# A change to a kernel

A Trainium2 kernel in Tile for eight cores. Each change is traced through the code before it is run; then its result is given, and at the end why.

## The inputs

From the reference program:

~~~python
kernel_name = 'mk_xattn_ffn_d1_seqx_r4_a789c2'
~~~

The reference program's inputs, by name, type and shape, before any split over the cores:

~~~text
x: bfloat16 [4, 512, 256]
ctx_1024: bfloat16 [4, 512, 256]
L0_xattn_Wq: bfloat16 [256, 256]
L0_xattn_bq: bfloat16 [256]
L0_xattn_Wo: bfloat16 [256, 256]
L0_xattn_bo: bfloat16 [256]
L0_ffn_gate_w: bfloat16 [8, 256]
L0_ffn_gate_b: bfloat16 [8]
L0_ffn_w1: bfloat16 [8, 256, 352]
L0_ffn_b1: bfloat16 [8, 352]
L0_ffn_w3: bfloat16 [8, 256, 352]
L0_ffn_b3: bfloat16 [8, 352]
L0_ffn_w2: bfloat16 [8, 352, 256]
L0_ffn_b2: bfloat16 [8, 256]
L0_ffn_sw1: bfloat16 [256, 352]
L0_ffn_sb1: bfloat16 [352]
L0_ffn_sw3: bfloat16 [256, 352]
L0_ffn_sb3: bfloat16 [352]
L0_ffn_sw2: bfloat16 [352, 256]
L0_ffn_sb2: bfloat16 [256]
~~~

## The kernel

This version passes the check below.

~~~python
from concourse import mybir
import concourse.bass as bass
from concourse.masks import make_identity
BF = mybir.dt.bfloat16
F32 = mybir.dt.float32
U32 = mybir.dt.uint32
I32 = mybir.dt.int32
AF = mybir.ActivationFunctionType
OP = mybir.AluOpType
AX = mybir.AxisListType
ENG = mybir.EngineType
EPS = 1e-5
NCH = 25
WARM = 5
GROUPS = [list(range(8))]
QLIM, KSCALE = 160.0, 0.4375
def input_shard_spec():
    return {
        "x": (("core_a", "core_b"), "hbm", None),
        "ctx_1024": (("core_a", "core_b"), None, None),
    }
def nosync(tc, a, b, why):
    tc.add_manual_dep(
        a.ins, b.ins.name,
        mybir.DependencyInfo(mybir.DependencyClass.NoSync, mybir.DependencyReason.DATA),
        reason=why,
    )
def kernel(tc, ins, outs):
    nc = tc.nc
    x, ctx = ins["x"], ins["ctx_1024"]
    Wq, bq, Wo, bo = (ins["L0_xattn_" + n] for n in ("Wq", "bq", "Wo", "bo"))
    P = {n: ins["L0_ffn_" + n] for n in ("gate_w", "gate_b", "w1", "b1", "w3", "b3", "w2", "b2", "sw1", "sb1", "sw3", "sb3", "sw2", "sb2")}
    out = outs[0]
    with (
        tc.sbuf_pool(name="cst", bufs=1) as cst,
        tc.sbuf_pool(name="wrk", bufs=2) as wrk,
        tc.psum_pool(name="ps", bufs=1) as ps,
    ):
        def T(shape, dt, name, pool=cst, **k):
            return pool.tile(shape, dt, name=name, **k)
        def SC(dt=F32):
            return scores.tile([128, 1024 if dt == F32 else 2048], dt, name="sc", tag="sc", bufs=2)
        def LB():
            return hidden.tile([128, 512], F32, name="lb", tag="lb", bufs=4)
        def FB(dt=F32):
            return ps.tile([128, 512 if dt == F32 else 1024], dt, name="fb", tag="fb", bufs=2)
        def MB(dt=F32):
            return ps.tile([128, 512 if dt == F32 else 1024], dt, name="mb", tag="mb", bufs=1)
        def OB(dt=F32):
            return ps.tile([128, 512 if dt == F32 else 1024], dt, name="ob", tag="ob", bufs=1)
        xs = T([128, 2, 256], BF, "xs")
        cx = T([128, 4, 256], BF, "cx")
        wq = T([128, 2, 256], BF, "wq")
        wo = T([128, 2, 256], BF, "wo")
        rq = T([2, 128], BF, "rq")
        rows = T([64, 128], BF, "rows")
        bob = T([128, 256], BF, "bob")
        gbb = T([128, 8], BF, "gbb")
        gw = T([8, 256], BF, "gw")
        b2a = T([128, 256], BF, "b2a")
        nc.scalar.dma_start(out=xs[:], in_=x[0].rearrange("(j p) d -> p j d", p=128))
        nc.sync.dma_start(out=cx[:], in_=ctx[0].rearrange("(j p) d -> p j d", p=128))
        nc.sync.dma_start(out=wq[:], in_=Wq[:, :].rearrange("(k p) d -> p k d", p=128))
        nc.sync.dma_start(out=rq[:], in_=bq[:].rearrange("(k p) -> k p", p=128))
        nc.scalar.preload_act_table_set("natural_log_exp_and_others")
        ident = T([128, 128], BF, "ident")
        make_identity(nc, ident[:])
        zero = T([128, 512], BF, "zero")
        nc.vector.memset(zero[:], 0.0)
        epst = T([128, 1], F32, "epst")
        nc.vector.memset(epst[:], EPS)
        mask = T([128, 8, 128], BF, "mask")
        nc.vector.memset(mask[:], 1.0)
        for hs in (0, 4):
            m = mask[:, hs:hs + 4, :]
            nc.gpsimd.affine_select(out=m, in_=m, compare_op=OP.is_ge, fill=0.0, base=-16 * hs,
                                    pattern=[[-16, 4], [0, 128]], channel_multiplier=1)
            nc.gpsimd.affine_select(out=m, in_=m, compare_op=OP.is_ge, fill=0.0, base=16 * hs + 15,
                                    pattern=[[16, 4], [0, 128]], channel_multiplier=-1)
        vaug = T([128, 4, 16, 17], BF, "vaug")
        nc.vector.memset(vaug[:, :, :, 16:17], 1.0)
        nc.vector.memset(rows[:], 0.0)
        nc.vector.memset(b2a[:], 0.0)
        ones = T([128, 1], BF, "ones")
        nc.vector.memset(ones[:], 1.0)
        iota8 = T([128, 8], F32, "iota8")
        nc.gpsimd.iota(iota8[:], pattern=[[1, 8]], base=0, channel_multiplier=0, allow_small_or_imprecise_dtypes=True)
        w1 = T([128, 2, 3168], BF, "w1")
        w3 = T([128, 2, 3168], BF, "w3")
        w2 = T([128, NCH, 256], BF, "w2")
        nc.sync.dma_start(out=wo[:], in_=Wo[:, :].rearrange("(k p) d -> p k d", p=128))
        nc.sync.dma_start(out=bob[:], in_=bo[:].partition_broadcast(128))
        nc.sync.dma_start(out=gw[:], in_=P["gate_w"][:, :])
        for w, src in ((w1, "sw1"), (w3, "sw3")):
            nc.sync.dma_start(out=w[:, :, 2816:3168], in_=P[src][:, :].rearrange("(k p) h -> p k h", p=128))
        nc.sync.dma_start(out=rows[2:24, :], in_=P["b1"][:, :].flatten().rearrange("(c p) -> c p", p=128))
        nc.sync.dma_start(out=rows[24:26, :], in_=P["sb1"][0:256].rearrange("(c p) -> c p", p=128))
        nc.sync.dma_start(out=rows[26:27, 0:96], in_=P["sb1"][256:352].rearrange("(c p) -> c p", p=96))
        nc.sync.dma_start(out=rows[27:49, :], in_=P["b3"][:, :].flatten().rearrange("(c p) -> c p", p=128))
        nc.sync.dma_start(out=rows[49:51, :], in_=P["sb3"][0:256].rearrange("(c p) -> c p", p=128))
        nc.sync.dma_start(out=rows[51:52, 0:96], in_=P["sb3"][256:352].rearrange("(c p) -> c p", p=96))
        nc.sync.dma_start(out=gbb[:], in_=P["gate_b"][:].partition_broadcast(128))
        for e0 in (0, 2, 4, 6):
            for w, src in ((w1, "w1"), (w3, "w3")):
                for k in range(2):
                    nc.sync.dma_start(
                        out=w[:, k, e0 * 352:(e0 + 2) * 352].rearrange("p (e h) -> p e h", e=2),
                        in_=P[src][e0:e0 + 2, k * 128:(k + 1) * 128, :].rearrange("e p h -> p e h"),
                    )
        nc.sync.dma_start(out=w2[:, 22:24, :], in_=P["sw2"][0:256, :].rearrange("(c p) d -> p c d", p=128))
        nc.sync.dma_start(out=w2[0:96, 24, :], in_=P["sw2"][256:352, :])
        nc.sync.dma_start(out=b2a[0:8, :], in_=P["b2"][:, :])
        nc.sync.dma_start(out=b2a[8:9, :], in_=P["sb2"][:].unsqueeze(0))
        w2f = P["w2"][:, :, :].rearrange("e h d -> (e h) d")
        for a, b in ((0, 11), (11, 22)):
            nc.sync.dma_start(out=w2[:, a:b, :], in_=w2f[a * 128:b * 128, :].rearrange("(c p) d -> p c d", p=128))
        st = T([128, 2, 6], F32, "st")
        mv = T([128, 2, 2], F32, "mv")
        rstd = T([128, 2], F32, "rstd")
        xn = T([128, 2, 256], BF, "xn")
        xnT = [T([128, 2, 128], BF, f"xnT{j}") for j in range(2)]
        QT = [[T([128, 128], BF, f"QT{j}{c}") for c in range(2)] for j in range(2)]
        KT = [T([128, 512], BF, f"KT{c}") for c in range(2)]
        bqb = T([128, 2], BF, "bqb")
        bq32 = T([128, 2], F32, "bq32")
        Qb = [[[T([128, 4, 128], BF, f"Qb{j}{c}{h}") for h in range(2)] for c in range(2)] for j in range(2)]
        ctT = [T([128, 512], BF, f"ctT{k}") for k in range(2)]
        sqK = [T([128, 512], BF, f"sqK{c}") for c in range(2)]
        sqQ = [[T([128, 128], BF, f"sqQ{j}{c}") for c in range(2)] for j in range(2)]
        indK = T([128, 8], BF, "indK")
        gm = T([128, 1], F32, "gm")
        gf = T([128, 1], BF, "gf")
        gi = T([1, 1], I32, "gi")
        cB = T([128, 256], F32, "cB")
        xr = T([128, 2, 256], F32, "xr")
        U = [T([128, NCH, 128], BF, f"U{j}") for j in range(2)]
        H = [T([128, NCH, 128], BF, f"H{j}") for j in range(2)]
        rwp = [T([128, 128], BF, f"rwp{j}") for j in range(2)]
        x2 = [T([128, 256], F32, f"x2{j}") for j in range(2)]
        x2T = [T([128, 2, 128], BF, f"x2T{j}") for j in range(2)]
        rw = [T([128, 8], F32, f"rw{j}") for j in range(2)]
        rwT = [T([128, 128], BF, f"rwT{j}") for j in range(2)]
        biasT = T([128, 64], F32, "biasT")
        gwT = T([128, 2, 8], BF, "gwT")
        for j in range(2):
            nc.gpsimd.memset(U[j][:, 24, :], 0.0)
            nc.gpsimd.memset(rwp[j][:], 0.0)
            nc.gpsimd.memset(rwp[j][:, 8:9], 1.0)
        def xstats(j):
            nc.vector.bn_stats(st[:, j, :], xs[:, j, :])
        def xaggr(j):
            nc.vector.bn_aggr(mv[:, j, :], st[:, j, :])
        def xrstd(j):
            nc.scalar.activation(rstd[:, j:j + 1], mv[:, j, 1:2], AF.Ln, bias=epst[:])
            nc.scalar.activation(rstd[:, j:j + 1], rstd[:, j:j + 1], AF.Exp, scale=-0.5)
        def xnorm(j):
            nc.vector.tensor_scalar(xn[:, j, :], xs[:, j, :], mv[:, j, 0:1], rstd[:, j:j + 1], OP.subtract, OP.mult)
        def xtrans(j, bank=MB):
            p = bank(BF)
            for k in range(2):
                nc.tensor.transpose(p[:, k * 128:(k + 1) * 128], xn[:, j, k * 128:(k + 1) * 128], ident[:])
            nc.vector.tensor_copy(xnT[j][:].rearrange("p k t -> p (k t)"), p[:, 0:256])
        def qproj(j, c, pool):
            q = pool()
            for k in range(2):
                nc.tensor.matmul(q[:, 0:128], wq[:, k, c * 128:(c + 1) * 128], xnT[j][:, k, :], start=k == 0, stop=k == 1)
            nc.vector.tensor_scalar(QT[j][c][:], q[:, 0:128], bq32[:, c:c + 1], None, OP.add)
        def qmask(j, c, h, eng):
            eng.tensor_tensor(Qb[j][c][h][:], QT[j][c][:].unsqueeze(1).to_broadcast([128, 4, 128]),
                              mask[:, 4 * h:4 * h + 4, :], OP.mult)
        def kproj(c):
            kp = FB()
            for k in range(2):
                nc.tensor.matmul(kp[:], wq[:, k, c * 128:(c + 1) * 128], ctT[k][:], start=k == 0, stop=k == 1)
            return kp
        def vproj(t2, eng):
            vp = FB()
            for t in (2 * t2, 2 * t2 + 1):
                for k in range(2):
                    nc.tensor.matmul(vp[:, (t % 2) * 256:(t % 2) * 256 + 256], ctT[k][:, t * 128:(t + 1) * 128], wq[:, k, :], start=k == 0, stop=k == 1)
            (eng.copy if eng is nc.scalar else eng.tensor_copy)(
                vaug[:, 2 * t2:2 * t2 + 2, :, 0:16], vp[:].rearrange("p (t h d) -> p t h d", t=2, d=16))
        def gwt(bank):
            rps = bank(BF)
            for k in range(2):
                nc.tensor.transpose(rps[:, 8 * k:8 + 8 * k], gw[:, k * 128:(k + 1) * 128], ident[0:8, 0:8])
            nc.vector.tensor_copy(gwT[:], rps[:, 0:16].rearrange("p (k e) -> p k e", k=2))
        def biast(bank):
            rps = bank(BF)
            nc.tensor.transpose(rps[:, 0:64], rows[:], ident[0:64, 0:64])
            nc.vector.tensor_copy(biasT[:], rps[:, 0:64])
        def residual(bank):
            cbp = bank()
            for c in range(2):
                nc.tensor.matmul(cbp[:, 0:256], bqb[:, c:c + 1].to_broadcast([128, 128]), wo[:, c, :], start=c == 0, stop=c == 1)
            nc.vector.tensor_tensor(cB[:], cbp[:, 0:256], bob[:], OP.add)
            for j in range(2):
                nc.gpsimd.tensor_tensor(xr[:, j, :], xs[:, j, :], cB[:], OP.add)
        def guard_squares():
            for c in range(2):
                nc.vector.tensor_tensor(sqK[c][:], KT[c][:], KT[c][:], OP.mult)
                for j in range(2):
                    nc.vector.tensor_tensor(sqQ[j][c][:], QT[j][c][:], QT[j][c][:], OP.mult)
        def guard_flag(bank):
            gp = bank()
            for c in range(2):
                for t in range(4):
                    i = c * 4 + t
                    nc.tensor.matmul(gp[:, i * 8:(i + 1) * 8], sqK[c][:, t * 128:(t + 1) * 128], indK[:], start=True, stop=True)
                for j in range(2):
                    i = 8 + c * 2 + j
                    nc.tensor.matmul(gp[:, i * 8:(i + 1) * 8], sqQ[j][c][:], mask[:, :, 0], start=True, stop=True)
            nc.vector.tensor_reduce(gm[:], gp[:, 0:96], AX.X, OP.max)
            nc.vector.tensor_scalar(gf[:], gm[:], QLIM, None, OP.is_gt)
        def guard_sum(bank):
            gp = bank()
            nc.tensor.matmul(gp[0:1, 0:1], gf[:], ones[:], start=True, stop=True)
            nc.vector.tensor_copy(gi[:], gp[0:1, 0:1])
        att = {}
        def S(k):
            j, s, p2 = k // 8, (k % 8) // 2, k % 2
            c, h = s // 2, s % 2
            sc = SC()
            for i in range(2):
                t = 2 * p2 + i
                nc.tensor.matmul(sc[:, i * 512:(i + 1) * 512], KT[c][:, t * 128:(t + 1) * 128],
                                 Qb[j][c][h][:].rearrange("p h q -> p (h q)"), start=True, stop=True)
            att[k] = sc
        def E(k):
            j, s, p2 = k // 8, (k % 8) // 2, k % 2
            if p2 == 0:
                att["pt", j, s] = T([128, 4, 512], BF, "pt", wrk)
            pt = att["pt", j, s]
            nc.scalar.activation(pt[:, 2 * p2:2 * p2 + 2, :], att.pop(k)[:].rearrange("p (t n) -> p t n", t=2), AF.Exp, scale=0.25)
        def PV(k):
            j, s = k // 8, (k % 8) // 2
            if s == 0:
                att["o", j] = OB()
            ov = att["o", j][:, 0:272].rearrange("p (h d) -> p h d", d=17)
            pt = att.pop(("pt", j, s))
            for h in range(4):
                for t in range(4):
                    nc.tensor.matmul(ov[:, 4 * s + h, :], pt[:, t, h * 128:(h + 1) * 128], vaug[:, t, 4 * s + h, :],
                                     start=t == 0, stop=t == 3)
        def normalise(at, o):
            ov = o[:, 0:272].rearrange("p (h d) -> p h d", d=17)
            rs = T([128, 16], F32, "rs", wrk)
            nc.vector.reciprocal(rs[:], ov[:, :, 16])
            nc.vector.tensor_tensor(at[:].rearrange("p (h d) -> p h d", d=16), ov[:, :, 0:16],
                                    rs[:].unsqueeze(2).to_broadcast([128, 16, 16]), OP.mult)
        def finish_attention(j):
            at = att["at", j] = T([128, 256], BF, "at", wrk)
            normalise(at, att["o", j])
            with tc.If(unsafe > 0, preferred_fallthrough_block=False):
                o = OB()
                ov = o[:, 0:272].rearrange("p (h d) -> p h d", d=17)
                for h in range(16):
                    s = MB()
                    nc.tensor.matmul(s[:], Qb[j][h // 8][h // 4 % 2][:, h % 4, :], KT[h // 8][:], start=True, stop=True)
                    mx = T([128, 1], F32, "mx", wrk)
                    pn = T([128, 512], BF, "pn", wrk)
                    pT = T([128, 4, 128], BF, "pT", wrk)
                    nc.vector.tensor_reduce(mx[:], s[:], AX.X, OP.max)
                    nc.vector.tensor_scalar(mx[:], mx[:], -0.25, None, OP.mult)
                    nc.scalar.activation(pn[:], s[:], AF.Exp, bias=mx[:], scale=0.25)
                    tp = MB(BF)
                    for t in range(4):
                        nc.tensor.transpose(tp[:, t * 128:(t + 1) * 128], pn[:, t * 128:(t + 1) * 128], ident[:])
                    nc.vector.tensor_copy(pT[:].rearrange("p t q -> p (t q)"), tp[:, 0:512])
                    for t in range(4):
                        nc.tensor.matmul(ov[:, h, :], pT[:, t, :], vaug[:, t, h, :], start=t == 0, stop=t == 3)
                normalise(at, o)
        def mid(j):
            def turn(dst, src):
                tp = MB(BF)
                for k in range(2):
                    nc.tensor.transpose(tp[:, k * 128:(k + 1) * 128], src[:, k * 128:(k + 1) * 128], ident[:])
                nc.vector.tensor_copy(dst[:].rearrange("p k t -> p (k t)"), tp[:, 0:256])
            at = att["at", j]
            aT = T([128, 2, 128], BF, "aT", wrk)
            turn(aT, at)
            yield "aT"
            op = MB()
            for k in range(2):
                nc.tensor.matmul(op[:, 0:256], aT[:, k, :], wo[:, k, :], start=k == 0, stop=k == 1)
            nc.vector.tensor_tensor(x2[j][:], op[:, 0:256], xr[:, j, :], OP.add)
            s2 = T([128, 6], F32, "s2", wrk)
            m2 = T([128, 2], F32, "m2", wrk)
            r2 = T([128, 1], F32, "r2", wrk)
            nc.vector.bn_stats(s2[:], x2[j][:])
            nc.vector.bn_aggr(m2[:], s2[:])
            yield "x2"
            nc.scalar.activation(r2[:], m2[:, 1:2], AF.Ln, bias=epst[:])
            nc.scalar.activation(r2[:], r2[:], AF.Exp, scale=-0.5)
            yield "r2"
            x2n = T([128, 256], BF, "x2n", wrk)
            nc.vector.tensor_scalar(x2n[:], x2[j][:], m2[:, 0:1], r2[:], OP.subtract, OP.mult)
            xf = T([128, 256], F32, "xf", wrk)
            xl = T([128, 256], BF, "xl", wrk)
            xlT = T([128, 2, 128], BF, "xlT", wrk)
            nc.gpsimd.tensor_scalar(xf[:], x2[j][:], m2[:, 0:1], r2[:], OP.subtract, OP.mult)
            nc.gpsimd.tensor_tensor(xl[:], xf[:], x2n[:], OP.subtract)
            yield "x2n"
            turn(x2T[j], x2n)
            yield "x2T"
            turn(xlT, xl)
            yield "xlT"
            lg = MB()
            for n, (v, k) in enumerate([(v, k) for v in (x2T[j], xlT) for k in range(2)]):
                nc.tensor.matmul(lg[:, 0:8], v[:, k, :], gwT[:, k, :], start=n == 0, stop=n == 3)
            nm = T([128, 1], F32, "nm", wrk)
            ex = T([128, 8], F32, "ex", wrk)
            se = T([128, 1], F32, "se", wrk)
            sm = T([128, 8], F32, "sm", wrk)
            bi = T([128, 8], F32, "bi", wrk)
            t8 = T([128, 8], F32, "t8", wrk)
            i8 = T([128, 8], U32, "i8", wrk)
            f2 = T([128, 2], F32, "f2", wrk)
            r0 = T([128, 8], F32, "r0", wrk)
            nc.vector.tensor_reduce(nm[:], lg[:, 0:8], AX.X, OP.max, negate=True)
            yield "logits"
            att["exp", j] = nc.scalar.activation(ex[:], lg[:, 0:8], AF.Exp, bias=nm[:], accum_out=se[:])
            yield "ex"
            nc.vector.reciprocal(se[:], se[:])
            yield
            nc.vector.tensor_scalar(sm[:], ex[:], se[:], None, OP.mult)
            yield
            nc.vector.tensor_tensor(bi[:], sm[:], gbb[:], OP.add)
            yield
            nc.vector.max(t8[:], bi[:])
            yield
            nc.vector.max_index(i8[:], t8[:], bi[:])
            yield
            nc.vector.tensor_copy(f2[:], i8[:, 0:2])
            yield
            nc.vector.scalar_tensor_tensor(r0[:], iota8[:], f2[:, 0:1], sm[:], OP.is_equal, OP.mult)
            nc.vector.scalar_tensor_tensor(rw[j][:], iota8[:], f2[:, 1:2], sm[:], OP.is_equal, OP.mult)
            yield
            nc.vector.tensor_tensor(rw[j][:], rw[j][:], r0[:], OP.add)
            yield
            nc.vector.tensor_copy(rwp[j][:, 0:8], rw[j][:])
            yield
            tp = MB(BF)
            nc.tensor.transpose(tp[:, 0:128], rwp[j][:], ident[:])
            nc.vector.tensor_copy(rwT[j][:], tp[:, 0:128])
            yield "rw"
        tails = []
        class Unit:
            def __init__(self, j, cs):
                self.j, self.cs = j, [(i, c, 96 if c == 24 else 128) for i, c in enumerate(cs)]
            def mm(self, bank):
                self.b, self.a = bank(), bank()
                for wt, f in ((w3, self.b), (w1, self.a)):
                    for i, c, m in self.cs:
                        for k in range(2):
                            nc.tensor.matmul(f[0:m, i * 128:(i + 1) * 128], wt[:, k, c * 128:c * 128 + m],
                                             x2T[self.j][:, k, :], start=k == 0, stop=k == 1)
            def bias(self, eng):
                self.tb = []
                for i, c, m in self.cs:
                    tb = T([128, 128], BF, "tb", wrk, bufs=14)
                    self.tb.append(tb)
                    b, b3c = self.b[0:m, i * 128:(i + 1) * 128], biasT[0:m, 27 + c:28 + c]
                    if eng == "act":
                        nc.scalar.activation(tb[0:m, :], b, AF.Identity, bias=b3c)
                    else:
                        nc.vector.tensor_scalar(tb[0:m, :], b, b3c, None, OP.add)
            def prod(self):
                for i, c, m in self.cs:
                    nc.vector.scalar_tensor_tensor(U[self.j][0:m, c, :], self.a[0:m, i * 128:(i + 1) * 128], biasT[0:m, 2 + c:3 + c],
                                                   self.tb[i][0:m, :], OP.add, OP.mult)
                    while tails and next(tails[0], "end") == "end":
                        tails.pop(0)
        def silu(j, c0, c1):
            a = nc.scalar.activation(H[j][:, c0:c1, :], U[j][:, c0:c1, :], AF.Silu)
            nosync(tc, a, att["exp", 1], "silu table after the exps")
        cuts = {352 * e // 128: (352 * e % 128, i) for i, e in enumerate((1, 2, 3, 5, 6, 7))}
        w2lo = T([128, 6, 256], BF, "w2lo")
        w2hi = T([128, 6, 256], BF, "w2hi")
        def split_w2():
            for c, (r, i) in cuts.items():
                nc.gpsimd.affine_select(out=w2lo[:, i, :], in_=w2[:, c, :], compare_op=OP.is_ge, fill=0.0,
                                        base=r - 1, pattern=[[0, 256]], channel_multiplier=-1)
                nc.gpsimd.affine_select(out=w2hi[:, i, :], in_=w2[:, c, :], compare_op=OP.is_ge, fill=0.0,
                                        base=-r, pattern=[[0, 256]], channel_multiplier=1)
        fin = [T([128, 256], BF, f"fin{j}") for j in range(2)]
        def layer2(j, banks):
            z = MB()
            for c in (22, 23, 24):
                m = 96 if c == 24 else 128
                nc.tensor.matmul(z[:, 0:256], H[j][0:m, c, :], w2[0:m, c, :], start=c == 22, stop=False)
            nc.tensor.matmul(z[:, 0:256], rwT[j][:], b2a[:], start=False, stop=True)
            acc = T([128, 256], F32, "acc", wrk)
            nc.vector.tensor_tensor(acc[:], z[:, 0:256], x2[j][:], OP.add)
            yield
            for e in range(8):
                oe = banks[e % len(banks)]()
                lo, hi = 352 * e, 352 * (e + 1)
                parts = []
                for c in range(lo // 128, (hi + 127) // 128):
                    w = w2[:, c, :]
                    if c in cuts:
                        w = (w2hi if c * 128 < lo else w2lo)[:, cuts[c][1], :]
                    parts.append((c, w))
                oo = oe[:, 0:256]
                for n, (c, w) in enumerate(parts):
                    nc.tensor.matmul(oo, H[j][:, c, :], w, start=n == 0, stop=n == len(parts) - 1)
                nc.vector.scalar_tensor_tensor(fin[j][:] if e == 7 else acc[:], oo, rw[j][:, e:e + 1], acc[:], OP.mult, OP.add)
                yield
        every = [T([128, 8, 256], BF, f"every{j}") for j in range(2)]
        def send(j, fin):
            with tc.collective(replica_groups=GROUPS, shared_outs=[every[j][:]], sems=1) as cc:
                (recv,) = cc.sems
                cc.remote_dma_broadcast_einops(every[j][:], fin[:], remote_sem=recv, repeat="R p f -> S p R f")
                cc.wait_inc(recv, 16, acquire=[every[j][:]])
            nc.sync.dma_start(out=out[:].flatten_outer_dims().rearrange("(r j p) d -> p j r d", j=2, p=128)[:, j], in_=every[j][:])
        def run(g, n=1000):
            for _ in range(n):
                if next(g, "end") == "end":
                    return
        def until(g, mark):
            for m in g:
                if m == mark:
                    return
        ordered = tc.manual_schedule(engines={ENG.PE, ENG.Activation, ENG.DVE})
        ordered.__enter__()
        scores_pool = tc.psum_pool(name="scores", bufs=1)
        scores = scores_pool.__enter__()
        junk = SC()
        for i in range(WARM):
            nc.tensor.matmul(junk[:, 0:512], zero[:, 0:128], zero[:], start=True, stop=True)
        xstats(0)
        xaggr(0)
        ctp = [OB(BF), FB(BF)]
        for k in range(2):
            for t in range(4):
                nc.tensor.transpose(ctp[k][:, t * 128:(t + 1) * 128], cx[:, t, k * 128:(k + 1) * 128], ident[:])
        nc.scalar.copy(ctT[0][:], ctp[0][:, 0:512])
        nc.vector.tensor_copy(ctT[1][:], ctp[1][:, 0:512])
        xrstd(0)
        xstats(1)
        kp0 = kproj(0)
        xnorm(0)
        xtrans(0)
        nc.scalar.copy(KT[0][:], kp0[:])
        bp = OB(BF)
        nc.tensor.transpose(bp[:, 0:2], rq[:], ident[0:2, 0:2])
        xaggr(1)
        xrstd(1)
        nc.vector.tensor_copy(bq32[:], bp[:, 0:2])
        nc.vector.tensor_copy(bqb[:], bp[:, 0:2])
        qproj(0, 0, MB)
        qmask(0, 0, 0, nc.vector)
        kp1 = kproj(1)
        nc.scalar.copy(KT[1][:], kp1[:])
        vproj(0, nc.scalar)
        S(0)
        S(1)
        xnorm(1)
        qmask(0, 0, 1, nc.vector)
        E(0)
        E(1)
        vproj(1, nc.vector)
        qproj(0, 1, MB)
        xtrans(1, OB)
        qmask(0, 1, 0, nc.vector)
        S(2)
        E(2)
        S(3)
        E(3)
        qproj(1, 0, MB)
        qmask(1, 0, 0, nc.vector)
        qmask(1, 0, 1, nc.gpsimd)
        PV(1)
        S(4)
        E(4)
        qmask(0, 1, 1, nc.vector)
        qproj(1, 1, FB)
        qmask(1, 1, 0, nc.gpsimd)
        qmask(1, 1, 1, nc.gpsimd)
        S(5)
        E(5)
        nc.vector.tensor_scalar(indK[:], mask[:, :, 0], KSCALE, None, OP.mult)
        guard_squares()
        PV(3)
        residual(FB)
        S(6)
        E(6)
        guard_flag(MB)
        S(7)
        E(7)
        PV(5)
        gwt(FB)
        S(8)
        E(8)
        guard_sum(FB)
        biast(MB)
        S(9)
        E(9)
        PV(7)
        unsafe = nc.values_load(gi[0:1, 0:1], engines=[ENG.PE, ENG.DVE, ENG.Activation], min_val=0, max_val=128)
        finish_attention(0)
        m0 = mid(0)
        S(10)
        E(10)
        until(m0, "aT")
        S(11)
        E(11)
        until(m0, "x2")
        until(m0, "r2")
        S(12)
        E(12)
        PV(9)
        S(13)
        E(13)
        PV(11)
        until(m0, "x2n")
        until(m0, "x2T")
        S(14)
        E(14)
        A = [Unit(0, cs) for cs in [(22, 23, 24)] + [(c, c + 1) for c in range(0, 22, 2)]]
        B = [Unit(1, cs) for cs in [(22, 23, 24)] + [tuple(range(c, c + 3)) for c in range(0, 18, 3)] + [(18, 19), (20, 21)]]
        def dve(u):
            u.mm(FB)
            u.bias("dve")
            u.prod()
        dve(A[1])
        S(15)
        E(15)
        PV(13)
        until(m0, "xlT")
        A[0].mm(FB)
        until(m0, "logits")
        until(m0, "ex")
        PV(15)
        finish_attention(1)
        ordered.__exit__(None, None, None)
        scores_pool.__exit__(None, None, None)
        hidden_pool = tc.psum_pool(name="hidden", bufs=1)
        hidden = hidden_pool.__enter__()
        m1 = mid(1)
        with tc.high_priority():
            until(m1, "x2T")
        A[0].bias("act")
        A[0].prod()
        banks = [LB, LB, FB]
        for n, u in enumerate(A[2:]):
            u.mm(banks[n % 3])
            u.bias("act")
            u.prod()
        run(m0)
        split_w2()
        with tc.high_priority():
            until(m1, "ex")
        for n, u in enumerate(B[:3]):
            u.mm(banks[(n + 1) % 3])
            u.bias("act")
            u.prod()
        silu(0, 22, 25)
        silu(0, 0, 6)
        silu(0, 6, 12)
        run(m1)
        for n, u in enumerate(B[3:6]):
            u.mm(banks[(n + 1) % 3])
            u.bias("act")
            u.prod()
        silu(0, 12, 17)
        silu(0, 17, 22)
        l2a = layer2(0, (OB, MB))
        run(l2a, 4)
        for n, u in enumerate(B[6:]):
            u.mm(banks[(n + 1) % 3])
            u.bias("act")
            u.prod()
        silu(1, 22, 25)
        silu(1, 0, 6)
        silu(1, 6, 12)
        silu(1, 12, 17)
        silu(1, 17, 22)
        run(l2a)
        l2b = layer2(1, (OB, MB))
        run(l2b)
        hidden_pool.__exit__(None, None, None)
        send(0, fin[0])
        send(1, fin[1])
~~~

## The check

Each version is built for the chip and then run in the instruction-level simulator with its race detector on. The run must end, and the outputs must be finite and agree with the reference within bounds. A version can fail by a data race, a semaphore race, a deadlock, NaN or inf, wrong values, a read of memory that it has not written, or a refusal by the build. The simulator fills memory that was never written with NaN and refuses most reads of bytes that still belong to an earlier tile. Tile gives a tile its slot at its first write; tiles of one tag take their slots in the order in which the code first writes them, while other ready work may be reordered; a deadlock over slots is found when the kernel is built.

## Change 1, to the kernel above

~~~diff
--- before.py
+++ after.py
@@ -81,7 +81,7 @@
         nc.vector.memset(vaug[:, :, :, 16:17], 1.0)
         nc.vector.memset(rows[:], 0.0)
         nc.vector.memset(b2a[:], 0.0)
-        ones = T([128, 1], BF, "ones")
+        ones = T([128, 128], BF, "ones")
         nc.vector.memset(ones[:], 1.0)
         iota8 = T([128, 8], F32, "iota8")
         nc.gpsimd.iota(iota8[:], pattern=[[1, 8]], base=0, channel_multiplier=0, allow_small_or_imprecise_dtypes=True)
@@ -130,7 +130,8 @@
         indK = T([128, 8], BF, "indK")
         gm = T([128, 1], F32, "gm")
         gf = T([128, 1], BF, "gf")
-        gi = T([1, 1], I32, "gi")
+        gi = T([128, 1], I32, "gi")
+        slow = [T([128, 256], BF, f"slow{j}") for j in range(2)]
         cB = T([128, 256], F32, "cB")
         xr = T([128, 2, 256], F32, "xr")
         U = [T([128, NCH, 128], BF, f"U{j}") for j in range(2)]
@@ -146,6 +147,7 @@
             nc.gpsimd.memset(U[j][:, 24, :], 0.0)
             nc.gpsimd.memset(rwp[j][:], 0.0)
             nc.gpsimd.memset(rwp[j][:, 8:9], 1.0)
+            nc.gpsimd.memset(slow[j][:], 0.0)
         def xstats(j):
             nc.vector.bn_stats(st[:, j, :], xs[:, j, :])
         def xaggr(j):
@@ -214,8 +216,8 @@
             nc.vector.tensor_scalar(gf[:], gm[:], QLIM, None, OP.is_gt)
         def guard_sum(bank):
             gp = bank()
-            nc.tensor.matmul(gp[0:1, 0:1], gf[:], ones[:], start=True, stop=True)
-            nc.vector.tensor_copy(gi[:], gp[0:1, 0:1])
+            nc.tensor.matmul(gp[:, 0:1], ones[:], gf[:], start=True, stop=True)
+            nc.vector.tensor_copy(gi[:], gp[:, 0:1])
         att = {}
         def S(k):
             j, s, p2 = k // 8, (k % 8) // 2, k % 2
@@ -248,28 +250,31 @@
             nc.vector.reciprocal(rs[:], ov[:, :, 16])
             nc.vector.tensor_tensor(at[:].rearrange("p (h d) -> p h d", d=16), ov[:, :, 0:16],
                                     rs[:].unsqueeze(2).to_broadcast([128, 16, 16]), OP.mult)
+        def shifted_attention():
+            with tc.If(unsafe > 0, preferred_fallthrough_block=False):
+                for j in range(2):
+                    o = MB()
+                    ov = o[:, 0:272].rearrange("p (h d) -> p h d", d=17)
+                    for h in range(16):
+                        s = FB()
+                        nc.tensor.matmul(s[:], Qb[j][h // 8][h // 4 % 2][:, h % 4, :], KT[h // 8][:], start=True, stop=True)
+                        mx = T([128, 1], F32, "mx", wrk)
+                        pn = T([128, 512], BF, "pn", wrk)
+                        pT = T([128, 4, 128], BF, "pT", wrk)
+                        nc.vector.tensor_reduce(mx[:], s[:], AX.X, OP.max)
+                        nc.vector.tensor_scalar(mx[:], mx[:], -0.25, None, OP.mult)
+                        nc.scalar.activation(pn[:], s[:], AF.Exp, bias=mx[:], scale=0.25)
+                        tp = FB(BF)
+                        for t in range(4):
+                            nc.tensor.transpose(tp[:, t * 128:(t + 1) * 128], pn[:, t * 128:(t + 1) * 128], ident[:])
+                        nc.vector.tensor_copy(pT[:].rearrange("p t q -> p (t q)"), tp[:, 0:512])
+                        for t in range(4):
+                            nc.tensor.matmul(ov[:, h, :], pT[:, t, :], vaug[:, t, h, :], start=t == 0, stop=t == 3)
+                    normalise(slow[j], o)
         def finish_attention(j):
             at = att["at", j] = T([128, 256], BF, "at", wrk)
             normalise(at, att["o", j])
-            with tc.If(unsafe > 0, preferred_fallthrough_block=False):
-                o = OB()
-                ov = o[:, 0:272].rearrange("p (h d) -> p h d", d=17)
-                for h in range(16):
-                    s = MB()
-                    nc.tensor.matmul(s[:], Qb[j][h // 8][h // 4 % 2][:, h % 4, :], KT[h // 8][:], start=True, stop=True)
-                    mx = T([128, 1], F32, "mx", wrk)
-                    pn = T([128, 512], BF, "pn", wrk)
-                    pT = T([128, 4, 128], BF, "pT", wrk)
-                    nc.vector.tensor_reduce(mx[:], s[:], AX.X, OP.max)
-                    nc.vector.tensor_scalar(mx[:], mx[:], -0.25, None, OP.mult)
-                    nc.scalar.activation(pn[:], s[:], AF.Exp, bias=mx[:], scale=0.25)
-                    tp = MB(BF)
-                    for t in range(4):
-                        nc.tensor.transpose(tp[:, t * 128:(t + 1) * 128], pn[:, t * 128:(t + 1) * 128], ident[:])
-                    nc.vector.tensor_copy(pT[:].rearrange("p t q -> p (t q)"), tp[:, 0:512])
-                    for t in range(4):
-                        nc.tensor.matmul(ov[:, h, :], pT[:, t, :], vaug[:, t, h, :], start=t == 0, stop=t == 3)
-                normalise(at, o)
+            nc.vector.copy_predicated(at[:], gi[:].to_broadcast([128, 256]), slow[j][:])
         def mid(j):
             def turn(dst, src):
                 tp = MB(BF)
@@ -291,7 +296,7 @@
             nc.vector.bn_aggr(m2[:], s2[:])
             yield "x2"
             nc.scalar.activation(r2[:], m2[:, 1:2], AF.Ln, bias=epst[:])
-            nc.scalar.activation(r2[:], r2[:], AF.Exp, scale=-0.5)
+            att["exp"] = nc.scalar.activation(r2[:], r2[:], AF.Exp, scale=-0.5)
             yield "r2"
             x2n = T([128, 256], BF, "x2n", wrk)
             nc.vector.tensor_scalar(x2n[:], x2[j][:], m2[:, 0:1], r2[:], OP.subtract, OP.mult)
@@ -319,8 +324,24 @@
             r0 = T([128, 8], F32, "r0", wrk)
             nc.vector.tensor_reduce(nm[:], lg[:, 0:8], AX.X, OP.max, negate=True)
             yield "logits"
-            att["exp", j] = nc.scalar.activation(ex[:], lg[:, 0:8], AF.Exp, bias=nm[:], accum_out=se[:])
-            yield "ex"
+            if j == 0:
+                nc.scalar.activation(ex[:], lg[:, 0:8], AF.Exp, bias=nm[:], accum_out=se[:])
+                yield "ex"
+            else:
+                th = T([128, 8], F32, "th", wrk)
+                nh = T([128, 1], F32, "nh", wrk)
+                nc.vector.tensor_scalar(nh[:], nm[:], 0.5, None, OP.mult)
+                a = nc.scalar.activation(th[:], lg[:, 0:8], AF.Tanh, bias=nh[:], scale=0.5)
+                nosync(tc, a, att["exp"], "tanh table after the exps")
+                yield "ex"
+                nc.vector.tensor_scalar(ex[:], th[:], -1.0, 1.0, OP.mult, OP.add)
+                yield
+                nc.vector.reciprocal(ex[:], ex[:])
+                yield
+                nc.vector.scalar_tensor_tensor(ex[:], th[:], 1.0, ex[:], OP.add, OP.mult)
+                yield
+                nc.vector.tensor_reduce(se[:], ex[:], AX.X, OP.add)
+                yield
             nc.vector.reciprocal(se[:], se[:])
             yield
             nc.vector.tensor_scalar(sm[:], ex[:], se[:], None, OP.mult)
@@ -373,7 +394,7 @@
                         tails.pop(0)
         def silu(j, c0, c1):
             a = nc.scalar.activation(H[j][:, c0:c1, :], U[j][:, c0:c1, :], AF.Silu)
-            nosync(tc, a, att["exp", 1], "silu table after the exps")
+            nosync(tc, a, att["exp"], "silu table after the exps")
         cuts = {352 * e // 128: (352 * e % 128, i) for i, e in enumerate((1, 2, 3, 5, 6, 7))}
         w2lo = T([128, 6, 256], BF, "w2lo")
         w2hi = T([128, 6, 256], BF, "w2hi")
@@ -499,6 +520,7 @@
         E(9)
         PV(7)
         unsafe = nc.values_load(gi[0:1, 0:1], engines=[ENG.PE, ENG.DVE, ENG.Activation], min_val=0, max_val=128)
+        shifted_attention()
         finish_attention(0)
         m0 = mid(0)
         S(10)
@@ -544,41 +566,45 @@
         A[0].bias("act")
         A[0].prod()
         banks = [LB, LB, FB]
-        for n, u in enumerate(A[2:]):
-            u.mm(banks[n % 3])
+        nb = [0]
+        def L1(u):
+            u.mm(banks[nb[0] % 3])
+            nb[0] += 1
             u.bias("act")
             u.prod()
+        for u in A[2:]:
+            L1(u)
         run(m0)
         split_w2()
-        with tc.high_priority():
-            until(m1, "ex")
-        for n, u in enumerate(B[:3]):
-            u.mm(banks[(n + 1) % 3])
-            u.bias("act")
-            u.prod()
+        L1(B[0])
+        L1(B[1])
         silu(0, 22, 25)
         silu(0, 0, 6)
+        L1(B[2])
+        l2a = layer2(0, (OB, MB))
+        l2b = layer2(1, (OB, MB))
+        run(l2a, 2)
         silu(0, 6, 12)
+        until(m1, "ex")
+        L1(B[3])
+        run(l2a, 2)
+        silu(0, 12, 17)
         run(m1)
-        for n, u in enumerate(B[3:6]):
-            u.mm(banks[(n + 1) % 3])
-            u.bias("act")
-            u.prod()
-        silu(0, 12, 17)
+        L1(B[4])
+        run(l2a, 1)
         silu(0, 17, 22)
-        l2a = layer2(0, (OB, MB))
-        run(l2a, 4)
-        for n, u in enumerate(B[6:]):
-            u.mm(banks[(n + 1) % 3])
-            u.bias("act")
-            u.prod()
+        L1(B[5])
+        run(l2a, 1)
+        L1(B[6])
+        run(l2a, 1)
         silu(1, 22, 25)
         silu(1, 0, 6)
+        L1(B[7])
+        L1(B[8])
         silu(1, 6, 12)
         silu(1, 12, 17)
         silu(1, 17, 22)
         run(l2a)
-        l2b = layer2(1, (OB, MB))
         run(l2b)
         hidden_pool.__exit__(None, None, None)
         send(0, fin[0])
~~~

### Trace

1. Hunks in order.
- `ones` grows to [128,128] BF (256 B a partition).
- `gi` becomes [128,1] I32, and two `slow{j}` tiles of [128,256] BF appear, zeroed by gpsimd.
- `guard_sum` swaps operands: `ones` is stationary, `gf` is moving, and the output is gp[:,0:1] in tag fb.
- The fallback moves out of `finish_attention` into one `shifted_attention` If over both j. It uses mb for `o` and fb for `s` and `tp`, and writes `slow[j]`. `finish_attention` gains `copy_predicated`.
- `att["exp"]` now names the r2 Exp. Mid 1 uses Tanh plus DVE arithmetic, with new wrk tiles `th` and `nh`. `silu` depends on `att["exp"]`.
- The tail interleaves L1 units, silu calls, l2a and m1. Bank choice goes through the counter `nb`.

2. Guard sum. `matmul(gp[:, 0:1], ones[:], gf[:])` computes ones.T @ gf, so each of the 128 output rows holds the count of flagged partitions. Both operands are BF16 and the output is one fp32 PSUM column, within one bank. `tensor_copy(gi[:], gp[:, 0:1])` converts 0..128 exactly to int32. `values_load(gi[0:1, 0:1], ... max_val=128)` reads row 0, which has the same value as before. `ones` has no other reader. The widths agree.

3. Does the fallback find its slots? Before it, `biast(MB)` ends with a DVE read that frees mb, and `guard_sum(FB)` frees fb by its copy. ob holds att["o",0], written by PV(1), PV(3), PV(5), PV(7) and not yet normalised, but the block no longer takes OB.
- j=0, h=0: `o` takes mb, `s` one fb slot, `tp` the other.
- h=1: `s` needs the first slot, last read by the Exp into `pn`, which precedes `tp`.
- h=15 is the same. Then `normalise(slow[0], o)` frees mb for j=1.
No circular wait arises.

4. Are its inputs written? KT[0], KT[1] and vaug come from the first projections. Qb[1][1][0] and Qb[1][1][1] come from gpsimd `qmask(1, 1, ...)`, issued after `qproj(1, 1, FB)` and before S(5). All 16 heads for both j therefore read written tiles. The accumulation groups in `ov` run one head at a time in disjoint 17-column slices. Each head's four matmuls finish before the next head's `start`, so a cleared has_written bit harms no open sum.

5. When the branch is skipped, what does `copy_predicated(at[:], gi[:].to_broadcast([128, 256]), slow[j][:])` read? `slow[j]` was filled by `nc.gpsimd.memset(slow[j][:], 0.0)`, so there is no NaN there; mask 0 keeps `at`. When taken, every mask row is positive and the whole `at` is replaced. The `at` bytes come from `normalise(at, ...)` one line earlier.
 The operands all start at partition 0 in SBUF, so the Trainium skill's rule on Vector inputs starting in different quadrants is met. `slow` depends on gpsimd and on the If; Tile generates the waits, and the If is scheduled as a unit. The mask is an integer, and a repeated source element is only a read. The skill does not say whether an int32 mask may go with bf16 data; no printed line refuses it.

6. Could an unshifted overflow leak through? `at` may hold inf or NaN only when the flag is set, and then it is overwritten by select, not by multiplication. Previously the If overwrote `at` the same way.

7. Tanh algebra. nm = -max and nh = nm/2, so th = tanh((lg - max)/2). Then ex = (1+th)/(1-th) = exp(lg - max). The range is th in [-1, 0], so 1-th lies in [1,2] and the reciprocal is finite. At the maximum ex = 1, so `se` is at least 1. Cancellation in 1+th costs about 1e-7 absolute, small beside softmax weights unless two gate scores tie. The in-place `scalar_tensor_tensor(ex, th, 1.0, ex, add, mult)` has identical input and output patterns. `se` is written by `tensor_reduce` before its reciprocal. Each operation is tracked through its tile.

8. Names and dependencies. `att["exp"]` is set in mid(0), then again in mid(1) inside `until(m1, "x2T")`. Every `silu` and the Tanh come later, so they bind mid(1)'s Exp. That Exp depends on `op`, `x2` and `m2` of j=1, none of which depends on a silu. No cycle.

9. Does the mb order (one slot) deadlock in the tail? First-write order is: m1 aT, op, x2T; m0 tp; l2a z; m1 xlT, lg; l2a e=1; m1 tp; e=3; e=5; e=7; l2b z, and so on.
- z needs H[0] 22..24 from `silu(0, 22, 25)`, plus rwT[0], finished by `run(m0)`; the acc add frees it.
- lg is freed by the max reduce and Tanh, neither waiting for a later mb tile.
- e=1 needs acc after e=0, which uses ob, freed by `finish_attention(1)`.
- m1's tp needs rwp[1], a chain from lg.
Each holder is released by work placed earlier.

10. Are H chunks produced before layer 2 reads them in program order?
- e=0: chunks 0..2, after silu(0,0,6).
- e=1: 2..5, same silu.
- e=2: 5..8, after silu(0,6,12).
- e=3: 8..10. e=4: 11..13, after silu(0,12,17). e=5: 13..16.
- e=6 and e=7: up to 21, after silu(0,17,22).
`split_w2()` precedes all. For j=1, silu(1,22,25) and (1,0,6) follow B[0], B[1], B[2]; (1,6,12) and (1,12,17) follow B[3] to B[6]; (1,17,22) follows B[7] and B[8]. `run(l2b)` comes after `run(m1)`, so rw[1] and rwT[1] exist.

11. Unit banks. A[2:] has ten units, so `nb` is 10 at B[0], giving 10 % 3 = 1, the old `(n + 1) % 3`. Nine B units are all consumed, B[0] to B[8]. A[0] holds both fb slots from `A[0].mm(FB)`, but its bias and prod precede the first FB unit A[4], and `finish_attention(1)` no longer uses any PSUM fallback tile.

12. Space. PSUM stays 4 banks plus 4 of scores, then hidden. SBUF grows by roughly 1.5 KiB, small.

13. No fault follows from the printed lines. The riskiest new access is the read of `slow[j]` on the skipped branch, closed by its gpsimd memset; the mask dtype pairing remains the least documented point. The forecast is a pass.

Verdict before the run: it passes the check (chance of passing: 80 in 100).

### Result

The version passed the check.

## Why change 1 passed

A near version deadlocked:

~~~text
concourse.bass_interp.DeadlockException: Deadlock detected!
Tile ob_496 (needed by I-495, BassTileConditionalBlock from kernel.py::254) is waiting for a slot of tag 'ob' (without tag= or offset=, a tile's tag is its name) of pool 'ps' (bufs=1); all of that tag's slots are held by ob_346.
If the tiles on a line above must be live at the same time, raise bufs= for their tag or give some of them another tag.
Core 0, ins I-1082, InstReciprocal from kernel.py::250 deadlocked waiting for instruction I-495, BassTileConditionalBlock from kernel.py::254 to start in instruction I-1082
[cut]
~~~

From that version to this one:

~~~diff
--- before.py
+++ after.py
@@ -254,8 +254,8 @@
             with tc.If(unsafe > 0, preferred_fallthrough_block=False):
                 for j in range(2):
-                    o = OB()
+                    o = MB()
                     ov = o[:, 0:272].rearrange("p (h d) -> p h d", d=17)
                     for h in range(16):
-                        s = MB()
+                        s = FB()
                         nc.tensor.matmul(s[:], Qb[j][h // 8][h // 4 % 2][:, h % 4, :], KT[h // 8][:], start=True, stop=True)
                         mx = T([128, 1], F32, "mx", wrk)
@@ -265,5 +265,5 @@
                         nc.vector.tensor_scalar(mx[:], mx[:], -0.25, None, OP.mult)
                         nc.scalar.activation(pn[:], s[:], AF.Exp, bias=mx[:], scale=0.25)
-                        tp = MB(BF)
+                        tp = FB(BF)
                         for t in range(4):
                             nc.tensor.transpose(tp[:, t * 128:(t + 1) * 128], pn[:, t * 128:(t + 1) * 128], ident[:])
~~~

The easiest place to break is the fallback's early position. `shifted_attention()` is called after `PV(7)` and before `finish_attention(0)`. At that point att["o", 0] still holds the only `ob` slot, because its release needs the `reciprocal` and multiply of `normalise(at, att["o", j])`, which come later.

Here the block never asks for `ob`. `o = MB()` takes `mb`, free once `biast(MB)` is copied out. `s = FB()` and `tp = FB(BF)` use the two `fb` slots, free once `guard_sum(FB)` is copied out. Since `o` keeps the single `mb` slot through all 16 heads, `s` and `tp` had to leave it too.

The near version had `o = OB()`. Its message says ob_496, needed by block I-495, waits while ob_346 holds all slots of `ob`, and I-1082, an InstReciprocal, waits for I-495. By the hunk headers line 250 is the reciprocal in `normalise` and line 254 the If, so I-1082, which waits for the block, is the reciprocal of `finish_attention(0)`, and ob_346 is att["o", 0], the last `ob` tile taken before the block: the block needs the slot that only the later reciprocal helps free.

The rule, from the message and the code: with `bufs=1`, a tile cannot be first written while the holder's last reader is ordered after it. In the kernel before the change, `o = OB()` stood after `normalise` in `finish_attention`, so the slot could be freed first.

The trace in hindsight. The forecast was right. Step 3 decided it: it saw att["o",0] in `ob`, not yet normalised, saw that "the block no longer takes OB", and traced `mb` and the two `fb` slots through the heads. 

Step 5 left the int32 mask with bf16 data open; the pass settles that the builder and simulator accept it, and nothing about the chip. Step 6 asserted the guard's bound without computing it. With the limits 160 and 160/0.4375, about 366, the scaled score stays at or below about 60.5, whose Exp fits in fp32. The last step named the `slow[j]` read as riskiest, though the `ob` slot was the nearer danger. The taken branch is not shown to have been run.

To carry over. When a conditional block that allocates PSUM tiles is moved ahead of the code that drains an accumulator, check for each tag in the block whether a live tile holds its slots and whether that tile's last reader now comes after the block.
